# A change to a kernel

A Trainium2 kernel in raw Bass. Each change is traced through the code before it is run; then its result is given, and at the end why.

## The inputs

From the reference program:

~~~python
kernel_name = 'mk_cond_resid_d4_seqx_r4_10edf6'
~~~

The reference program's inputs, by name, type and shape:

~~~text
x: float32 [32, 64, 512]
itok_Bx257_0_4111: int32 [32, 257]
itok_B_37_3939: int32 [32]
itok_B_0_7: int32 [32]
itok_B_0_3: int32 [32]
itok_B_0_6: int32 [32]
L0_cond_Wq: float32 [512, 512]
L0_cond_Wk: float32 [256, 512]
L0_cond_Wv: float32 [256, 512]
L0_cond_Wo: float32 [512, 512]
L0_cond_q_norm_scale: float32 [64]
L0_cond_k_norm_scale: float32 [64]
L0_cond_k_blocks: float32 [4112, 4, 16, 64]
L0_cond_v_blocks: float32 [4112, 4, 16, 64]
L1_cond_weights: float32 [8, 64, 64]
L2_cond_W_base: float32 [512, 512]
L2_cond_Wt: float32 [512, 512]
L2_cond_A: float32 [4, 16, 512]
L2_cond_B_w: float32 [4, 512, 16]
L2_cond_Wp: float32 [512, 512]
L2_cond_scaling: float32 [4]
L3_cond_W: float32 [512, 512]
L3_cond_A: float32 [8, 16, 512]
L3_cond_Bm: float32 [8, 512, 16]
L3_cond_scalings: float32 [8]
~~~

## The kernel

This version passes the check below. Parts that the changes do not touch are left out, as marked.

~~~python
import concourse.bass as bass
from concourse import mybir
from contextlib import ExitStack
def paged_attention_mix_lora(nc, A):
    f32, fr = mybir.dt.float32, mybir.dt.float32r
    i32, u32 = mybir.dt.int32, mybir.dt.uint32
    ALU = mybir.AluOpType
    ACT = mybir.ActivationFunctionType
    AX = mybir.AxisListType
    NSEQ, NPAIR = 32, 16
    ROW = 516
    NROWS = 4112 * 16
    NSTEP = 128
    NB, NT = 5, 3
    BIG = 1e30
    EPS = 1e-6
    MAGIC = 12582912.0
    TWO_PI = (6.28125, 0.0019350051879882812, 3.0199159819e-07)
# ... lines 19 to 25 stand in the diff
        kn_d = nc.dram_tensor("kn_d", [2048, ROW], f32, kind="Internal").ap()
        ix_d = nc.dram_tensor("ix_d", [2, 32, 320], f32, kind="Internal").ap()
        g2_d = nc.dram_tensor("g2_d", [64, 512], f32, kind="Internal").ap()
        g3_d = nc.dram_tensor("g3_d", [128, 512], f32, kind="Internal").ap()
        e_d = nc.dram_tensor("e_d", [32, 128, 128], f32, kind="Internal").ap()
        class Area:
            def __init__(self, t, start, size):
                self.t, self.at, self.end = t, start, start + size
            def take(self, n):
                a, self.at = self.at, self.at + n
                assert self.at <= self.end, (self.at, self.end)
                return self.t[:, a:a + n]
        top, top_r = Area(M, 0, SIZE), Area(MR, 0, SIZE_R)
        def area(n, whole=top, views=2):
            a = whole.at
# ... lines 41 to 52 stand in the diff
        def v3(ap, a):
            return ap.rearrange("p (a b) -> p a b", a=a)
        def v4(ap, a, b):
            return ap.rearrange("p (a b c) -> p a b c", a=a, b=b)
# ... lines 57 to 71 stand in the diff
        sc23, eps = cst_a.take(2), cst_a.take(1)
        bm = cst_a.take(4)
# ... lines 74 to 79 stand in the diff
        TE = g_a.take(1024).rearrange("p (o e b) -> p o e b", o=16, e=2)
        TI = v3(g_a.take(96), 3)
        offt = v3(g_a.take(512), 16)
        v0, v4 = v3(g_a.take(512), 16), v3(g_a.take(512), 16)
        XA, XB = v3(g_a.take(192), 2), v3(g_a.take(192), 2)
        Xt = v3(g_a.take(176), 2)
        eq = v3(g_a.take(960), 6)
        junk = [g_a.take(96) for _ in range(6)]
# ... lines 88 to 94 left out
        s4, ridx = g_a.take(1).bitcast(i32), g_a.take(2).bitcast(u32)
# ... lines 96 to 101 left out
        WKVhl = [v3(r_a.take(2048), 4) for _ in range(2)]
        WQhl = [v3(r_a.take(2048), 4) for _ in range(2)]
        NX = 6
        xhl = [[v3(ar.take(512), 4) for _ in range(2)] for ar in (r_a, r_a, wo_b, wo_b, wo_b, wo_b)]
        xraw = [v3(x_a.take(512), 4) for _ in range(2)]
# ... lines 107 to 114 stand in the diff
        small = [[s_a.take(4) for _ in range(7)] for _ in range(2)]
        t_c.take(512)
        ang = t_c.take(512)
        U, K = v3(t_c.take(1024), 2), v3(t_c.take(1024), 2)
        p_c.take(2304)
        first = [p_c.take(512) for _ in range(4)]
        wtR, wptR, w3R, wbR = (v3(qn_b.take(2048), 4) for _ in range(4))
        split = [[c_b.take(512) for _ in range(4)] for _ in range(2)]
        a2t, b2t = v3(p_a.take(256), 4), v3(p_a.take(256), 4)
        a3t, g3 = v3(p_a.take(512), 4), p_a.take(512)
# ... lines 125 to 147 stand in the diff
        tabq = v3(p_b.take(128), 2)
        taq, tbq, smq = p_b.take(512), p_b.take(512), p_b.take(512)
        Gs = ring(p_b, 2, 512)
        xn = ring(p_b, 2, 512)
        Er = ring(p_b, 2, 256)
        osv = ring(p_b, 2, 512)
        sem = {n: ctx.enter_context(nc.semaphore("done_" + n)) for n in ("T", "A", "V", "G")}
        queue = {n: [] for n in ("T", "A", "V", "G", "S")}
        place = {n: {} for n in ("T", "A", "V", "G", "S")}
        now = [0.0]
        def job(eng, name, waits, fn, at=None):
            queue[eng].append((now[0] if at is None else at, name, waits, fn))
        class Transfers:
            def __init__(self, name):
                self.sem, self.n = ctx.enter_context(nc.semaphore(name)), 0
            def go(self, eng, waits, fn, at=None):
                self.n += 16
                queue[eng].append((now[0] if at is None else at, None, waits, lambda e, s=self.sem: fn(e).then_inc(s, 16)))
                return (self, self.n)
        def in_order():
            for eng, jobs in queue.items():
                jobs.sort(key=lambda j: j[0])
                for _, name, _, _ in jobs:
# ... lines 171 to 173 left out
        def emit(eng, e):
            seen = {}
            for _, name, waits, fn in queue[eng]:
# ... lines 177 to 181 left out
                ins = fn(e)
                if name is not None:
                    ins.then_inc(sem[eng], 1)
        def load(name, dst, src, waits=(), at=None):
            return Transfers(name).go("S", list(waits), lambda e: e.dma_start(dst, src), at)
        def copy(dst, src):
            return lambda e: e.activation(dst, src, ACT.Copy)
        def sub(dst, a, b):
            return lambda e: e.tensor_tensor(dst, a, b.bitcast(f32), ALU.subtract)
# ... lines 191 to 198 left out
        def mm(e, out, l, r, start, stop):
            return e.matmul(out, l, r, start=start, stop=stop)
        plan, clock = {}, 7.2
        for name in ("F2T KV0 G2T KV1 KV2 Q0 Q1 KV3 C0 Q2 KV4 C1 KV5 C2 Q3 KV6 C3 KV7 F3T Q4 KV8 H G2 Q5 KV9 F2tr Q6 KV10 turn "
                     "E0 E1 E2 E3 KV11 Q7 KV12 Q8 KV13 Q9 KV14 KV15 Q10 Q11 Q12 Q13 Q14 KT0 KT1 Q15 end").split():
            plan[name] = clock
# ... lines 205 to 212 stand in the diff
        ld_b2 = load("ld_b2", b2t, A["b2t"], at=-7)
        ld_wpt = load("ld_wpt", wptR, A["wpt"], at=-6)
        ld_w3 = load("ld_w3", w3R, A["w3t"], at=0)
        ld_wb = load("ld_wb", wbR, A["wb"], at=0)
        ld_a3 = load("ld_a3", a3t, A["a3t"], at=0)
        ld_g3 = load("ld_g3", g3, A["g3"], at=0)
        ld_sc = load("ld_sc", sc23, A["sc23"], at=0)
        ld_seq = load("ld_seq", seq[0:1, :], A["seq"], at=0)
        xld = [Transfers(f"ld_x{i}") for i in range(2)]
        ld_x = {}
        def load_x(j):
            ld_x[j] = xld[j % 2].go("S", [("V", ("xl", j - 2))] if j >= 2 else [("G", "ones")],
                                    lambda e: e.dma_start(xraw[j % 2], A["xT"][j]), (-18.1, -15, -5)[j] if j < 3 else plan[f"KV{j}"] - 14)
        for k in range(4):
            d = load(f"ld_wkv{k}", first[k], A["wkv"][:, k, :], at=-18 + 0.1 * k)
            job("A", ("wkvh", k), [d], copy(WKVhl[0][:, k, :], first[k]), 8.3 + 0.7 * k)
            job("GGVV"[k], ("wkvl", k), [("A", ("wkvh", k))], sub(WKVhl[1][:, k, :], first[k], WKVhl[0][:, k, :]), 8.5 + 0.9 * k)
        for k in range(4):
            d = load(f"ld_wq{k}", first[k], A["wq"][:, k, :], [("GGVV"[k], ("wkvl", k))], -4)
            job("A", ("wqh", k), [d], copy(WQhl[0][:, k, :], first[k]), (17.1, 17.15, 20, 20)[k])
            job("GGVV"[k], ("wql", k), [("A", ("wqh", k))], sub(WQhl[1][:, k, :], first[k], WQhl[0][:, k, :]),
# ... lines 234 to 241 left out
        job("V", "ridx", [("V", "s4")], tt(ridx, s4.to_broadcast([128, 2]), cR, ALU.add))
        rg = Transfers("rg")
        rg.go("G", [("V", "ridx")], lambda e: e.indirect_dma_start(
            R, None, A["tabw"], bass.IndirectOffsetOnAxis(ap=ridx[:, 0:1], axis=0)))
        got_R = rg.go("G", [], lambda e: e.indirect_dma_start(
            W5[0:32, :], None, A["tabw"], bass.IndirectOffsetOnAxis(ap=ridx[0:32, 1:2], axis=0)))
# ... lines 248 to 253 left out
        job("V", "thr", [], ts(thr, kvrow, -1.0, 256.0, ALU.mult, ALU.add))
        job("V", "posf", [ld_inv], ts(posf, kvp, tcol, None, ALU.add), 3.2)
        job("V", "bit", [("V", "an")], ts(bit, an, 1.0, None, ALU.min))
        job("V", "kvm", [("V", "krm")], lambda e: e.tensor_copy(kvm, krm))
        job("V", "nbit", [("V", "bit")], ts(nbit, bit, -1.0, 1.0, ALU.mult, ALU.add))
        kvb = kvm.unsqueeze(1).to_broadcast([128, 16, 32])
        job("V", "ang", [("V", "posf")], tt(ang.rearrange("p (j f) -> p j f", j=16),
                                            posf.unsqueeze(2).to_broadcast([128, 16, 32]),
                                            inv.unsqueeze(1).to_broadcast([128, 16, 32]), ALU.mult), 3.3)
        I2P = 0.15915494309189535
        job("V", "u0", [("V", "ang")], ts(U[:, 0, :], ang, I2P, None, ALU.mult), 3.9)
        job("V", "u1", [], ts(U[:, 1, :], ang, I2P, 0.25, ALU.mult, ALU.add), 4.2)
        job("V", "k0", [("V", "u1")], ts(K, U, MAGIC, None, ALU.add), 4.5)
# ... lines 267 to 269 left out
        job("V", "r1", [("V", "k1")], stt(U, K, -TWO_PI[0], ang.unsqueeze(1).to_broadcast([128, 2, 512]),
                                          ALU.mult, ALU.add), 5.7)
# ... lines 272 to 283 left out
        job("V", "Rf", [got_R], lambda e: e.tensor_copy(Rf, R))
        job("V", "W5f", [], lambda e: e.tensor_copy(W5f[0:32, :], W5[0:32, :]))
# ... lines 286 to 298 left out
        job("V", "Wb", [("T", "wrow")], lambda e: e.tensor_copy(Wb, bank[5][:, 0:160]))
# ... lines 300 to 305 left out
        greatest.free = {}
# ... lines 307 to 318 left out
        src, dst, width = XA, XB, 96
        prev = "X1"
        for n, s in enumerate((8, 4, 2, 1)):
# ... lines 322 to 327 left out
            src, dst = dst, src
# ... lines 329 to 336 left out
        def f2t(h):
            def fn(e):
                for k in (2 * h, 2 * h + 1):
                    i = mm(e, bank[7][0:64, :], a2t[:, k, :], wtR[:, k, :], k == 0, k == 3)
                return i
# ... lines 342 to 359 left out
        for k in range(4):
            now[0] = plan[f"C{k}"] - 5
            sp = split[k % 2]
            free = [("T", ("C", k - 2))] if k >= 2 else []
# ... lines 364 to 422 left out
        e_done = tabw.go("S", [("A", ("Fe", 3))], lambda e: e.dma_start(
# ... lines 424 to 433 left out
        def split_x(j):
            s = xhl[j % NX]
            t = (8.2, 11.7, 16.5)[j] if j < 3 else plan[f"KV{j}"] - 5
            free = [("T", ("Q", j - NX))] if j >= NX else []
            job("A", ("xh", j), [ld_x[j]] + free, copy(s[0], xraw[j % 2]), t)
            job("V", ("xl", j), [("A", ("xh", j))], sub(s[1], xraw[j % 2], s[0]), t + 0.6)
        def proj(j, W, b):
            def fn(e):
                s = xhl[j % NX]
                for k in range(4):
                    for n, (p, q) in enumerate(COMBOS):
                        i = mm(e, bank[b][:, :], s[p][:, k, :], W[q][:, k, :], k == 0 and n == 0, k == 3 and n == 2)
                return i
# ... lines 447 to 450 left out
        def newton(pre, n, t, u, ss, vv, rt, r0, na, nb, rr, scale, waits, free):
            job("A", (pre + "rt", n), waits + free + [("G", "eps")], lambda e: e.activation(rt, ss, ACT.Sqrt, bias=eps, scale=1.0 / 64), t + 0.7)
            job("V", (pre + "vv", n), waits + free, ts(vv, ss, 1.0 / 64, EPS, ALU.mult, ALU.add), u)
# ... lines 454 to 457 left out
        def tile_kv(j):
# ... lines 459 to 466 left out
            free = [("V", ("Ak", j - 2)), ("G", ("Bk", j - 2))] if before else []
# ... lines 468 to 483 left out
            job("V", ("s0", j), [("G", ("Bk", j)), ("V", ("Ak", j))] + ([("V", ("rmk", j - 1))] if j else []),
                tt(s4_[:, :, 0:32], a4[:, :, 0:32], b4[:, :, 32:64], ALU.add), t + 5.1)
            job("V", ("s1", j), [], tt(s4_[:, :, 32:64], a4[:, :, 32:64], b4[:, :, 0:32], ALU.add), t + 5.3)
            job("V", ("rmk", j), [("V", ("s1", j)), ("V", ("krr", j))] + wrote,
                tt(v3(row[:, 0:256], 4), s4_, rr.unsqueeze(2).to_broadcast([128, 4, 64]), ALU.mult), t + 5.6)
            kn_done[j] = knw[j % NROW].go("S", [("V", ("rmk", j)), ("A", ("evv", j)), ("G", ("ones", NROW - 1))],
                                    lambda e: e.dma_start(kn_d[128 * j:128 * j + 128, :], row), t + 7)
        def tile_q(j):
            t = plan[f"Q{j}"]
            b = 0 if j in (11, 13, 15) else 1
            free = [("A", ("evv", 15) if j == 11 else ("evq", j - 2 if j > 11 else j - 1))] if j else []
            job("T", ("Q", j), [("G", ("wql", 1)), ("V", ("wql", 3))] + free, proj(j, WQhl, b), t)
            job("A", ("evq", j), [("T", ("Q", j))] + ([("T", "G2"), ("G", ("P3l", 3))] if j >= 8 else [("T", "G2T")]), copy(qn[:, j, :], bank[b][:, :]), t + 2.7)
            job("A", ("sqq", j), [("A", ("evq", j))] + ([("V", ("ssq", j - 1))] if j else []),
                lambda e: e.activation(sqq, qn[:, j, :], ACT.Square), t + 2.7)
            job("V", ("ssq", j), [("A", ("sqq", j))],
                lambda e: e.tensor_reduce(SSQ[:, j, :], v3(sqq, 8), AX.X, ALU.add), t + 3.8)
        def norm_q(h):
            t = plan[f"Q{8 * h + 7}"] + 4.5
            half = slice(8 * h, 8 * h + 8)
            newton("q", h, t, 1012 if h else t, SSQ[:, half], *nq, RQ[:, half], -0.0625, [("V", ("ssq", 8 * h + 7))], [("V", ("qrr", 0))] if h else [])
        def rope_q(j, t, early=None, steps=(1, 1, 2.5, 2.5)):
            free = [("V", ("q1", j - 1))] if j else pre_end
            job("G", ("tabqA", j), [("A", "sin"), ("V", "scl2")] + free, table(tabq[:, 0], j, 0, sc4, 1), early or t)
# ... lines 508 to 511 left out
            job("V", ("Aq", j), [("G", ("tabqB", j)), ("A", ("evq", j))] + free, tt(a8, q8, bc(0), ALU.mult), t + steps[0])
            job("V", ("Bq", j), [], tt(b8, q8, bc(1), ALU.mult), t + steps[1])
            job("V", ("q0", j), [("V", ("Bq", j))] + ([("V", ("rmq", j - 1))] if j else []),
                tt(s8[:, :, 0:32], a8[:, :, 0:32], b8[:, :, 32:64], ALU.add), t + steps[2])
            job("V", ("q1", j), [], tt(s8[:, :, 32:64], a8[:, :, 32:64], b8[:, :, 0:32], ALU.add), t + steps[2])
            job("V", ("rmq", j), [("V", ("q1", j)), ("V", ("qrr", j // 8))],
# ... lines 518 to 529 left out
        def turn(e):
            b = bank[7]
            for n in range(4):
                w, c = n // 2, n % 2
                e.transpose(b[:, 32 * n:32 * n + 32], Y32[0:32, w, 128 * c:128 * c + 128], ident[0:32, 0:32])
            for h in range(2):
                i = mm(e, b[64 * h:64 * h + 64, 128:160], Y32[0:32, 1, 256:320], ident[0:32, 0:32], True, True)
            return i
        now[0] = plan["turn"]
# ... lines 539 to 553 stand in the diff
        def gather_new(b):
            for c in range(2):
                patched[b] = gs[b % NB].go("G", [cached[b], *kn_all],
# ... lines 557 to 567 stand in the diff
        for k in range(4):
            buf = (stage + [G[NB - 1][:, n, 0:512] for n in range(2)])[k]
            d = load(f"ld_wo{k}", buf, A["wo"][:, k, :], [e_done], plan["KV15"] + 10)
            job("A", ("woh", k), [d, ("T", ("Q", 15))], copy(WOhl[0][:, k, :], buf), 1016 + 2.5 * k)
# ... lines 572 to 579 stand in the diff
            job("G", ("z0", n), [], lambda e, n=n: e.memset(zT[n], 0.0), plan["KV15"] + 11)
        w1ld = [Transfers(f"w1ld{i}") for i in range(2)]
        eld = [Transfers(f"eld{i}") for i in range(2)]
        gld = [Transfers(f"gld{i}") for i in range(2)]
        xnld = [Transfers(f"xnld{i}") for i in range(2)]
        outs = [Transfers(f"outs{i}") for i in range(2)]
        w1_in, e_in, g_in, xn_in, out_of = {}, {}, {}, {}, {}
        def value(e, n, hi):
            return e.value_load(seq[0:1, n:n + 1], min_val=0, max_val=hi)
        def load_pair(j):
            s = j % 2
            xn_in[j] = xnld[s].go("S", pre_end + ([("V", ("x1", j - 2))] if j >= 2 else []),
                                  lambda e: e.dma_start(xn[s], A["xn"][128 * j:128 * j + 128, :]))
            for h in range(2):
                b = 2 * j + h
                def w1(e, b=b, h=h):
                    r = value(e, b, 7)
                    return e.dma_start(BD[s][64 * h:64 * h + 64, 64 * h:64 * h + 64],
                                       A["w1"][bass.ds(r, 1), :, :].rearrange("o c d -> (o c) d"))
                w1_in[j] = w1ld[s].go("S", [ld_seq, ("G", ("bd0", 1))] + ([("G", ("BDI", j - 2))] if j >= 2 else []), w1)
            for h in range(2):
                b = 2 * j + h
                def ge(e, b=b, h=h):
                    r2, r3 = value(e, 32 + b, 3), value(e, 64 + b, 7)
                    return e.dma_start(Er[s][:, 128 * h:128 * h + 128],
                                       e_d[bass.ds(r2 * 8 + r3, 1), :, :].rearrange("o p x -> (o p) x"))
                e_in[j] = eld[s].go("S", [("G", ("El", j - 2))] if j >= 2 else [e_done], ge)
                def g2(e, b=b, h=h):
                    r2 = value(e, 32 + b, 3)
                    return e.dma_start(Gs[s][32 * h:32 * h + 16, :],
                                       g2_d[bass.ds(r2 * 16, 16), :])
                def g3l(e, b=b, h=h):
                    r3 = value(e, 64 + b, 7)
                    return e.dma_start(Gs[s][32 * h + 16:32 * h + 32, :],
                                       g3_d[bass.ds(r3 * 16, 16), :])
                gld[s].go("S", [("T", ("x4", j - 2))] if j >= 2 else [], g2)
                g_in[j] = gld[s].go("S", [], g3l)
        def add_eye(j):
            s = j % 2
            job("G", ("BDI", j), [w1_in[j]] + ([("T", ("L1", j - 2))] if j >= 2 else []),
                tt(BDI[s], BD[s], ident, ALU.add))
            er = Er[s].rearrange("p (s k r) -> p s k r", s=2, k=4)
            job("A", ("Eh", j), [e_in[j]] + ([("T", ("z", j - 2))] if j >= 2 else [("T", ("Q", 15))]), copy(Es[s][:, 0], er))
            job("G", ("El", j), [("A", ("Eh", j))], sub(Es[s][:, 1], er, Es[s][:, 0]))
        def mask(b, at=None):
# ... lines 625 to 645 stand in the diff
                for c in range(4):
# ... lines 647 to 696 stand in the diff
            j = b // 2
            def fn(e):
                for p in range(2):
                    i = e.transpose(bank[7][:, 128 * p:128 * p + 128], osb[b % 2][:, 128 * p:128 * p + 128], ident)
                return i
            job("T", ("oT", b), [("V", ("on", b))] + before, fn)
            src = bank[7][:, 0:256].rearrange("p (c t) -> p c t", c=4)
            h, l = (oT[j % 2][:, n, :, 64 * (b % 2):64 * (b % 2) + 64] for n in range(2))
            job("A", ("oTh", b), [("T", ("oT", b))] + ([("T", ("Wo", j - 2))] if j >= 2 else []), copy(h, src))
            job("V", ("oTl", b), [("A", ("oTh", b))], sub(l, src, h))
        def outproj(j, part):
            def fn(e):
                for k in (0, 1) if part == 0 else (2, 3):
                    for n, (x, y) in enumerate(COMBOS):
                        i = mm(e, bank[6][:, :], oT[j % 2][:, x, k, :], WOhl[y][:, k, :],
                               k == 0 and n == 0, k == 3 and n == 2)
                return i
            name = ("Woa", j) if part == 0 else ("Wo", j)
            waits = [("V", ("oTl", 2 * j + 1)), ("V", ("wol", 3))] + ([("A", ("out", j - 1))] if j else [("V", "Hb"), ("A", "F2s")])
            job("T", name, waits if part == 0 else [], fn)
            if part:
                job("V", ("x1", j), [("T", ("Wo", j)), xn_in[j]] + ([("T", ("L1", j - 1))] if j else []),
                    tt(x1, bank[6][:, :], xn[j % 2], ALU.add))
        def mixtok(j, before):
            def fn(e):
                for c in range(4):
                    i = mm(e, bank[7][:, 128 * c:128 * c + 128], x1[:, 128 * c:128 * c + 128], BDI[j % 2], True, True)
                return i
            job("T", ("L1", j), [("V", ("x1", j)), ("G", ("BDI", j))] + before, fn)
            src = v3(bank[7][:, :], 4)
            job("A", ("x2h", j), [("T", ("L1", j))] + ([("T", ("x4b", j - 1))] if j else []), copy(x2T[0], src))
            job("V", ("x2l", j), [("A", ("x2h", j))], sub(x2T[1], src, x2T[0]))
        def lowrank(j):
            s = j % 2
            def fn(e):
                for h in range(2):
                    for k in range(4):
                        for n, (x, y) in enumerate(COMBOS):
                            i = mm(e, bank[7][0:32, 64 * h:64 + 64 * h], Es[s][:, x, h, k, :],
                                   x2T[y][:, k, 64 * h:64 * h + 64], k == 0 and n == 0, k == 3 and n == 2)
                return i
            job("T", ("z", j), [("V", ("x2l", j)), ("G", ("El", j))], fn)
            for h in range(2):
                job("A", (f"zc{h}", j), [("T", ("z", j)), ("G", ("z0", 1))] + ([("T", ("x4", j - 2))] if j >= 2 else []),
                    copy(zT[s][32 * h:32 * h + 32, 64 * h:64 * h + 64], bank[7][0:32, 64 * h:64 * h + 64]))
        def final(j, part):
            s = j % 2
            def fn(e):
                if part < 2:
                    for k in (0, 1) if part == 0 else (2, 3):
                        for n, (x, y) in enumerate(COMBOS):
                            i = mm(e, bank[6][:, :], x2T[x][:, k, :], Chl[y][:, k, :], k == 0 and n == 0, False)
                else:
                    i = mm(e, bank[6][:, :], zT[s][0:64, :], Gs[s][0:64, :], False, True)
                return i
            name = (("x4a", j), ("x4b", j), ("x4", j))[part]
            waits = ([("V", ("x2l", j)), ("V", ("Cl", 3))], [], [("A", ("zc1", j)), g_in[j]])[part]
            job("T", name, waits, fn)
            if part == 2:
                job("A", ("out", j), [("T", ("x4", j))] + ([out_of[j - 2]] if j >= 2 else [("V", ("wol", 3))]),
                    copy(osv[s], bank[6][:, :]))
                out_of[j] = outs[s].go("S", [("A", ("out", j))],
                                       lambda e: e.dma_start(A["out"][128 * j:128 * j + 128, :], osv[s]))
        for b in range(3):
            mask(b, plan["KV15"] + 1 + 2 * b)
        now[0] = plan["KV15"] + 10
        gather_new(0)
# ... lines 764 to 772 stand in the diff
        load_pair(0)
        load_pair(1)
        keysT(0, 0, plan["KT0"])
        keysT(0, 1, plan["KT1"])
        queriesT(0, [("V", "idxN")], plan["end"])
        keysT(1, 0, 1006)
        keysT(1, 1, 1008)
        for i in range(-2, NSTEP + 14):
# ... lines 781 to 783 left out
            if g == 0 and 1 <= b <= NSEQ:
                normed(b - 1)
            if i + 2 < NSTEP:
                scores(i + 2)
            if 0 <= i + 1 < NSTEP:
                probsT(i + 1)
            if i + 2 < NSTEP:
                softmax(i + 2)
            if i >= 0:
                jp = j - 1
                if k == 1 and 0 <= jp < NPAIR:
                    headsT(2 * jp + 1, [("V", ("oTl", 2 * jp))])
                if g == 0 and 1 <= b and b + 1 < NSEQ:
                    keysT(b + 1, 0)
                if g == 1 and 1 <= b and b + 1 < NSEQ:
                    keysT(b + 1, 1)
                if k == 0 and 0 <= jp - 1 < NPAIR:
                    final(jp - 1, 2)
                    if jp + 1 < NPAIR:
                        load_pair(jp + 1)
                if k == 1 and 0 <= jp < NPAIR:
                    add_eye(jp)
# ... lines 806 to 812 stand in the diff
                    mixtok(jp, [("V", ("oTl", 2 * jp + 1))])
                if k == 5 and 0 <= jp < NPAIR:
                    lowrank(jp)
                if k == 6 and 0 <= jp < NPAIR:
                    final(jp, 0)
# ... lines 818 to 824 stand in the diff
                    if b >= 1 and b + 2 < NSEQ:
                        mask(b + 2)
                    if 1 <= b and b + NB - 1 < NSEQ:
# ... lines 828 to 837 stand in the diff
            @block.sync
            def _(e):
                emit("S", e)
                for t, n in closing:
                    e.wait_ge(t.sem, n)
            @block.tensor
            def _(e):
                emit("T", e)
            @block.scalar
            def _(e):
                emit("A", e)
            @block.vector
            def _(e):
                emit("V", e)
            @block.gpsimd
            def _(e):
                emit("G", e)
    return place, queue
_INV = [0x3f800000, 0x3f3ff911, 0x3f0ff59a, 0x3ed7e89b, 0x3ea1e89b, 0x3e72d423, 0x3e361887, 0x3e088d77,
        0x3dcccccd, 0x3d99940d, 0x3d6655c2, 0x3d2cba15, 0x3d0186e3, 0x3cc2434f, 0x3c91ad39, 0x3c5a7bf2,
# ... lines 858 to 871 stand in the diff
def _layout(np, x, tables, lens, subj, a2, a3, p):
    def rows(w):
        return np.ascontiguousarray(w.reshape(4, 128, -1).transpose(1, 0, 2))
    def heads(w):
        return w.reshape(2, 2, 2, 64, 512).transpose(0, 2, 1, 3, 4).reshape(512, 512)
    c, r = _constants(np)
    i32 = np.int32
    ii = np.concatenate([np.tile(lens, 4)[:, None], np.broadcast_to(r, (128, 2)), np.tile([[8, 4, 2, 1]], (128, 1)),
                         np.tile(lens[None, :], (128, 1)), np.repeat(lens.reshape(16, 2).T, 64, axis=0),
                         np.zeros((128, 1))], 1).astype(i32)
    padded = np.pad(tables, ((0, 0), (16, 8)))
    n = 4112 * 16
    cache = np.ones((n, 516), np.float32)
    cache[:, 0:256] = p["k_blocks"].transpose(0, 2, 1, 3).reshape(n, 256)
    cache[:, 256:].reshape(n, 4, 65)[:, :, 0:64] = p["v_blocks"].transpose(0, 2, 1, 3).reshape(n, 4, 64)
    sc = np.zeros((128, 2), np.float32)
    sc[:64, 0], sc[:, 1] = np.repeat(p["scaling"], 16), np.repeat(p["scalings"], 16)
    return {
        "ii": ii, "cst": c, "scl": np.concatenate([p["q_norm_scale"], p["k_norm_scale"]])[None, :],
        "seq": np.concatenate([subj, a2, a3]).astype(i32)[None, :],
        "tabw": np.stack([padded[:, n:n + 276] for n in range(6)], 2).reshape(-1, 6),
        "cache": cache,
        "xT": np.ascontiguousarray(x.reshape(16, 128, 4, 128).transpose(0, 3, 2, 1)),
        "xn": x.reshape(2048, 512),
        "wkv": rows(np.concatenate([p["Wk"], p["Wv"]]).T), "wq": rows(heads(p["Wq"]).T),
        "wo": rows(heads(np.ascontiguousarray(p["Wo"].T))),
# ... lines 898 to 900 left out
        "g3": np.ascontiguousarray(p["Bm"].transpose(0, 2, 1)).reshape(128, 512), "sc23": sc,
    }
def kernel(x, itok_Bx257_0_4111, itok_B_37_3939, itok_B_0_7, itok_B_0_3, itok_B_0_6, **rest):
    import numpy as np
# ... lines 905 to 907 left out
    for k, v in rest.items():
        name = k.split("_cond_")[1]
        p[{"A": "A2" if k.startswith("L2") else "A3"}.get(name, name)] = np.asarray(v)
    arrays = _layout(np, np.asarray(x), np.asarray(itok_Bx257_0_4111), np.asarray(itok_B_37_3939),
                     np.asarray(itok_B_0_7), np.asarray(itok_B_0_3), np.asarray(itok_B_0_6), p)
# ... lines 913 to 916 left out
    aps["out"] = nc.dram_tensor("out", (2048, 512), mybir.dt.float32, kind="ExternalOutput").ap()
    paged_attention_mix_lora(nc, aps)
    r = run_bass_kernel_spmd(nc, [{"in_" + n: np.ascontiguousarray(a) for n, a in arrays.items()}], core_ids=[0])
    return r.results[0]["out"].reshape(32, 64, 512)
~~~

## The check

Each version is built for the chip and then run in the instruction-level simulator with its race detector on. The run must end, and the outputs must be finite and agree with the reference within bounds. A version can fail by a data race, a semaphore race, a deadlock, NaN or inf, wrong values, a read of memory that it has not written, or a refusal by the build. The simulator fills memory that was never written with NaN and refuses most reads of bytes that still belong to an earlier tile.

## Change 1, to the kernel above

~~~diff
--- before.py
+++ after.py
@@ -19,7 +19,7 @@
     COMBOS = ((0, 0), (0, 1), (1, 0))
     ctx = ExitStack()
     with ctx:
-        SIZE, SIZE_R = 30344, 18432
+        SIZE, SIZE_R = 30096, 18432
         M = ctx.enter_context(nc.sbuf_tensor("M", [128, SIZE], f32))
         MR = ctx.enter_context(nc.sbuf_tensor("MR", [128, SIZE_R], fr))
         bank = [ctx.enter_context(nc.psum_tensor(f"bank{i}", [128, 512], f32)) for i in range(8)]
@@ -41,12 +41,12 @@
             whole.take(n)
             return [Area(whole.t, a, n) for _ in range(views)]
         qn_a, qn_b = area(8192)
-        cst_a, _ = area(2760)
+        cst_a, _ = area(2892)
         g_a, g_b = area(NB * 1032 + NT * 516)
-        x_a, x_b = area(1024)
+        x_a, x_b = area(1152)
         t_a, t_b, t_c = area(5136, views=3)
         s_a, s_b = area(768)
-        p_a, p_b, p_c = area(5600, views=3)
+        p_a, p_b, p_c = area(5248, views=3)
         c_a, c_b = area(4096, top_r)
         wo_a, wo_b = area(4096, top_r)
         r_a, r_b = area(4096 + 4096 + 2048, top_r)
@@ -57,15 +57,15 @@
         qn = v3(qn_a.take(8192), 16)
         Chl = [v3(c_a.take(2048), 4) for _ in range(2)]
         WOhl = [v3(wo_a.take(2048), 4) for _ in range(2)]
-        cst = cst_a.take(492)
-        ident, ub = cst[:, 0:128], cst[:, 128:448]
-        inv, tcol, sgn = cst[:, 448:480], cst[:, 480:481], cst[:, 484:488]
-        blk = cst[0:64, 488:492]
+        cst = cst_a.take(556)
+        ident, ub = cst[:, 0:128], cst[:, 128:512]
+        inv, tcol, sgn = cst[:, 512:544], cst[:, 544:545], cst[:, 548:552]
+        blk = cst[0:64, 552:556]
         cs = cst_a.take(1024).rearrange("p (c j f) -> p c j f", c=2, j=16)
         sclA, sclB = cst_a.take(128), cst_a.take(128)
         idxC = v3(cst_a.take(64).bitcast(u32), 2)
         idxW = v3(cst_a.take(64).bitcast(u32), 2)
-        idxN = cst_a.take(16).bitcast(u32)
+        idxN = cst_a.take(32).bitcast(u32)
         thr = cst_a.take(32)
         seq = cst_a.take(96).bitcast(i32)
         ii = cst_a.take(56).bitcast(i32)
@@ -74,6 +74,7 @@
         ones = cst_a.take(128)
         RQ = v3(cst_a.take(128), 16)
         SSQ = v3(cst_a.take(128), 16)
+        nq = [v3(cst_a.take(64), 8) for _ in range(5)]
         G = [v3(g_b.take(1032), 2) for _ in range(NB)]
         N = [g_b.take(516) for _ in range(NT)]
         ES = M[:, g_b.at - 4096:g_b.at].rearrange("p (c k r) -> p c k r", c=32, k=4)
@@ -107,8 +108,7 @@
         kk = [t_a.take(256) for _ in range(2)]
         ta, tb = [t_a.take(256) for _ in range(2)], [t_a.take(256) for _ in range(2)]
         sm, sqk, sqq = t_a.take(256), t_a.take(256), t_a.take(512)
-        nq = [v3(t_a.take(64), 8) for _ in range(5)]
-        t_a.take(192)
+        t_a.take(512)
         NROW = 4
         rows = [t_a.take(516) for _ in range(NROW)]
         tabk = [v3(s_a.take(128), 2) for _ in range(2)]
@@ -125,23 +125,23 @@
         F2T, G2T = p_a.take(512), v3(p_a.take(256), 4)
         Hb, F2s = v3(p_a.take(512), 4), p_a.take(256)
         F3T, Gt = p_a.take(512), p_a.take(512)
-        p_a.take(480)
+        p_a.take(128)
         stage = [p_a.take(512) for _ in range(2)]
         F2v = F2s.rearrange("p (k e r) -> p k e r", k=4, e=4)
         def ring(ar, n, size, f=lambda ap: ap):
             return [f(ar.take(size)) for _ in range(n)]
-        KT = ring(r_b, 2, 1280, lambda ap: ap.rearrange("p (h g s) -> p h g s", h=2, g=2))
+        KT = ring(r_b, 2, 1280, lambda ap: ap.rearrange("p (g s) -> p g s", g=4))
         oT = ring(r_b, 2, 1024, lambda ap: ap.rearrange("p (h c t) -> p h c t", h=2, c=4))
-        qT = ring(r_b, 2, 1024, lambda ap: ap.rearrange("p (h b c t) -> p h b c t", h=2, b=2, c=4))
+        qT = ring(r_b, 2, 1536, lambda ap: ap.rearrange("p (h b c t) -> p h b c t", h=3, b=2, c=4))
         x2T = [v3(r_b.take(512), 4) for _ in range(2)]
         Es = ring(r_b, 2, 512, lambda ap: ap.rearrange("p (h s k r) -> p h s k r", h=2, s=2, k=4))
-        PTs = ring(t_b, 3, 384)
-        P = ring(t_b, 3, 384)
+        PTs = ring(t_b, 2, 640)
+        P = t_b.take(1280)
         rec, mn, _ = t_b.take(8), t_b.take(8), t_b.take(240)
         osb = ring(t_b, 2, 256)
         Sm = ring(t_b, 3, 320)
         x1 = t_b.take(512)
-        Mb = ring(x_b, 3, 320)
+        Mb = ring(x_b, 3, 384)
         zT = ring(s_b, 2, 128)
         BD = ring(s_b, 2, 128)
         BDI = ring(s_b, 2, 128)
@@ -205,8 +205,8 @@
             clock += {"F2T": 5.4, "G2T": 1.7, "F3T": 3.4, "G2": 3.4, "H": 0.9, "F2tr": 0.3, "turn": 0.4, "KT0": 0.6, "KT1": 0.6}.get(
                 name, 1.7 if name[0] == "E" else 2.6)
         ld_ii = load("ld_ii", ii, A["ii"], at=-20)
-        ld_inv = load("ld_inv", cst[:, 448:492], A["cst"][:, 448:492], at=-18.5)
-        ld_cst = load("ld_cst", cst[:, 0:448], A["cst"][:, 0:448], at=-18.15)
+        ld_inv = load("ld_inv", cst[:, 512:556], A["cst"][:, 512:556], at=-18.5)
+        ld_cst = load("ld_cst", cst[:, 0:512], A["cst"][:, 0:512], at=-18.15)
         ld_scl = load("ld_scl", sclA, A["scl"].partition_broadcast(128), at=-8)
         ld_a2 = load("ld_a2", a2t, A["a2t"], at=-18.3)
         ld_wt = [load(f"ld_wt{n}", wtR[:, 2 * n:2 * n + 2, :], A["wt"][:, 2 * n:2 * n + 2, :], at=-18.2) for n in range(2)]
@@ -539,15 +539,14 @@
         job("T", "turn", [back, ("V", "gt2")], turn)
         job("V", "idxC", [("T", "turn")], lambda e: e.tensor_copy(idxC, v3(bank[7][:, 0:64], 2)))
         job("V", "idxW", [], lambda e: e.tensor_copy(idxW, v3(bank[7][:, 64:128], 2)))
-        job("V", "idxN0", [], lambda e: e.tensor_copy(idxN[0:64, :], bank[7][0:64, 128:160:2]))
-        job("V", "idxN", [], lambda e: e.tensor_copy(idxN[64:128, :], bank[7][64:128, 129:160:2]))
+        job("V", "idxN", [], lambda e: e.tensor_copy(idxN, bank[7][:, 128:160]))
         kn_all = [kn_done[j] for j in range(16 - NROW, 16)]
         gs = [Transfers(f"gather{i}") for i in range(NB)]
         tsem = [Transfers(f"tail{i}") for i in range(NT)]
         cached, patched, tailed = {}, {}, {}
         def gather_cache(b):
             for c in range(2):
-                cached[b] = gs[b % NB].go("G", ([("V", "idxN"), ("T", "turn")] if b < 2 else [e_done] + [("V", ("wol", 3))] * (b == NB - 1)) + ([("T", ("PV", 4 * (b - NB) + 3))] if b >= NB else []),
+                cached[b] = gs[b % NB].go("G", ([("V", "idxN"), ("T", "turn")] if b < 2 else [e_done] + [("V", ("wol", 3))] * (b == NB - 1)) + ([("T", ("PV", 2 * (b - NB) + 1))] if b >= NB else []),
                                           lambda e, c=c: e.indirect_dma_start(
                     G[b % NB][:, c, :], None, A["cache"], bass.IndirectOffsetOnAxis(ap=idxC[:, c, b:b + 1], axis=0),
                     bounds_check=NROWS - 1, oob_is_err=False))
@@ -557,11 +556,16 @@
                                            lambda e, c=c: e.indirect_dma_start(
                     G[b % NB][:, c, :], None, kn_d, bass.IndirectOffsetOnAxis(ap=idxW[:, c, b:b + 1], axis=0),
                     bounds_check=2047, oob_is_err=False))
-        def gather_tail(j):
-            tailed[j] = tsem[j % NT].go("G", [e_done, *kn_all] + ([("T", ("PV", 8 * (j - NT) + 7))] if j >= NT else []),
+        def gather_tail(b, at=None):
+            n = N[b % NT]
+            tailed[b] = tsem[b % NT].go("G", [e_done, *kn_all] + ([("T", ("PV", 2 * (b - NT) + 1))] if b >= NT else []),
                                         lambda e: e.indirect_dma_start(
-                N[j % NT], None, kn_d, bass.IndirectOffsetOnAxis(ap=idxN[:, j:j + 1], axis=0),
+                n, None, kn_d, bass.IndirectOffsetOnAxis(ap=idxN[:, b:b + 1], axis=0),
                 bounds_check=2047, oob_is_err=False))
+        def zero_tail(b, at=None):
+            v = N[b % NT][:, 256:516].rearrange("p (c e d) -> p c e d", c=2, e=2)
+            job("V", ("zero0", b), [tailed[b]], lambda e: e.memset(v[0:64, :, 1, :], 0.0), at)
+            job("V", ("zero", b), [], lambda e: e.memset(v[64:128, :, 0, :], 0.0), at)
         for b in range(NB):
             now[0] = (plan["turn"] + 2, plan["turn"] + 6, plan["KV15"] + 5.5, 1000, 1026)[b]
             gather_cache(b)
@@ -572,8 +576,6 @@
             job("V", ("wol", k), [("A", ("woh", k))], sub(WOhl[1][:, k, :], buf, WOhl[0][:, k, :]), 1017 + 2.5 * k)
         now[0] = plan["KV15"] + 9.5
         end1 = [("V", ("rmk", 15)), *kn_all]
-        for n in range(3):
-            job("G", ("pad", n), end1 + [("V", ("ssq", 15))], lambda e, n=n: e.memset(P[n][:, 320:384], 0.0), 1003)
         for n in range(2):
             job("G", ("bd0", n), end1, lambda e, n=n: e.memset(BD[n], 0.0), plan["KV15"] + 11)
         for n in range(2):
@@ -625,21 +627,25 @@
             job("G", ("mask", b), [("V", ("min", 4 * (b - 3) + 3))] if b >= 3 else [("V", ("xl", 15))],
                 ts(Mb[b % 3], ub, thr[:, b:b + 1], BIG, ALU.is_lt, ALU.mult), at)
         def keysT(b, gp, at=None):
-            sl, j, r = b % NB, b // 2, 64 * (b % 2)
+            sl = b % NB
             n = 2 * b + gp
             o = bank[5 if n == 1 else 4]
             def fn(e):
                 c0 = 128 * gp
                 for c in range(2):
-                    e.transpose(o[:, 128 * c:128 * c + 128], G[sl][:, c, c0:c0 + 128], ident)
-                return e.transpose(o[:, 256:320], N[j % NT][r:r + 64, c0:c0 + 128], ident[r:r + 64, r:r + 64])
+                    e.transpose(o[:, 64 + 128 * c:192 + 128 * c], G[sl][:, c, c0:c0 + 128], ident)
+                for c in (0, 320):
+                    i = e.transpose(o[:, c:c + 64], N[b % NT][0:64, c0:c0 + 128], ident[0:64, 0:64])
+                return i
             free = [("A", ("Ee", 2)), ("A", ("Ee", 3))][n:n + 1] or [
-                ("V", ("qTl", n // 4)) if n >= 4 and n % 4 == 0 else ("V", ("KTl", n - 1))]
-            job("T", ("KT", n), [patched[b], tailed[j]] + free, fn, at)
-            h, l = KT[b % 2][:, 0, gp, :], KT[b % 2][:, 1, gp, :]
-            job("A", ("KTh", n), [("T", ("KT", n))] + ([("T", ("S", 4 * b - 5))] if b >= 2 else []),
-                copy(h, o[:, 0:320]), at and at + 0.6)
-            job("V", ("KTl", n), [("A", ("KTh", n))], sub(l, o[:, 0:320], h), at and at + 1)
+                ("V", ("qTl1", n // 4)) if n >= 4 and n % 4 == 0 else ("V", ("KTl1", n - 1))]
+            job("T", ("KT", n), [patched[b], tailed[b]] + free, fn, at)
+            for h in range(2):
+                k, s = KT[b % 2][:, 2 * gp + h, :], o[64 * h:64 * h + 64, 64 - 64 * h:384 - 64 * h]
+                hi, lo = k[64 * h:64 * h + 64], k[64 - 64 * h:128 - 64 * h]
+                job("A", (f"KTh{h}", n), [("T", ("KT", n))] + ([("T", ("S", 4 * b - 5))] if b >= 2 else []),
+                    copy(hi, s), at and at + 0.6)
+                job("V", (f"KTl{h}", n), [("A", (f"KTh{h}", n))], sub(lo, s, hi), at and at + 1)
         def queriesT(j, before, at=None):
             o = bank[4 if j else 7]
             def fn(e):
@@ -647,50 +653,62 @@
                     i = e.transpose(o[:, 128 * c:128 * c + 128], qn[:, j, 128 * c:128 * c + 128], ident)
                 return i
             job("T", ("qT", j), [("V", ("rmq", j))] + before, fn, at)
-            src = o[:, :].rearrange("p (c b t) -> p c b t", c=4, b=2)
-            h, l = (qT[j % 2][:, n].rearrange("p b c t -> p c b t") for n in range(2))
-            job("A", ("qTh", j), [("T", ("qT", j))] + ([("T", ("S", 8 * j - 9))] if j >= 2 else []), copy(h, src), at and at + 0.05)
-            job("V", ("qTl", j), [("A", ("qTh", j))], sub(l, src, h), at and at + 0.1)
+            src = o[:, :].rearrange("p (c b t) -> p b c t", c=4, b=2)
+            free = [("T", ("S", 8 * j - 9))] if j >= 2 else []
+            for n in range(2):
+                r, x = slice(64 * n, 64 * n + 64), slice(64 - 64 * n, 128 - 64 * n)
+                q = qT[j % 2]
+                job("A", (f"qTh{n}", j), [("T", ("qT", j))] + free, copy(q[r, n], src[r]), at and at + 0.05)
+                job("A", (f"qTx{n}", j), [], copy(q[x, n], src[r]), at and at + 0.06)
+                job("V", (f"qTl{n}", j), [("A", (f"qTx{n}", j))], sub(q[r, 2], src[r], q[r, n]), at and at + 0.1)
         def scores(i):
             b, g = i // 4, i % 4
-            j, gp, r = b // 2, g // 2, 64 * (g % 2)
-            def fn(e):
-                for n, (x, y) in enumerate(COMBOS):
-                    q = qT[j % 2][r:r + 64, x, b % 2, 2 * gp:2 * gp + 2, :].rearrange("p c t -> p (c t)")
-                    m = mm(e, bank[i % 2][:, 0:320], q, KT[b % 2][r:r + 64, y, gp, :], n == 0, n == 2)
-                return m
-            job("T", ("S", i), [("V", ("KTl", 2 * b + gp)), ("V", ("qTl", j))] +
+            j, gp, h = b // 2, g // 2, g % 2
+            r = slice(64 * h, 64 * h + 64)
+            odd = 64 - 64 * h
+            def fn(e):
+                q = [qT[j % 2][:, x, b % 2, 2 * gp:2 * gp + 2, :].rearrange("p c t -> p (c t)") for x in (h, 2)]
+                k = KT[b % 2][:, g, :]
+                mm(e, bank[i % 2][:, 0:320], q[0], k, True, False)
+                return mm(e, bank[i % 2][:, 0:320], q[1][r], k[r], False, True)
+            job("T", ("S", i), [("V", ("KTl1", 2 * b + gp)), ("V", ("qTl1", j)), ("A", ("qTx1", j))] +
                 ([("V", ("min", i - 2))] if i >= 2 else [("A", ("evq", 15)), ("A", ("evv", 15))]), fn)
             job("V", ("min", i), [("T", ("S", i)), ("G", ("mask", b))] + [("A", ("exp", i - 3)) if i >= 3 else ("V", ("ssq", 15))],
-                lambda e: e.tensor_tensor_reduce(Sm[i % 3], bank[i % 2][:, 0:320], Mb[b % 3], 1.0, 3e38, ALU.add, ALU.min,
-                                                 mn[:, i % 8:i % 8 + 1]))
+                lambda e: e.tensor_tensor_reduce(Sm[i % 3], bank[i % 2][:, 0:320], Mb[b % 3][:, odd:odd + 320], 1.0, 3e38,
+                                                 ALU.add, ALU.min, mn[:, i % 8:i % 8 + 1]))
         def softmax(i):
-            job("A", ("exp", i), [("V", ("min", i))] + ([("T", ("PT", i - 3))] if i >= 3 else [("T", ("Q", 15))]),
-                lambda e: e.activation(P[i % 3][:, 0:320], Sm[i % 3], ACT.Exp, bias=mn[:, i % 8:i % 8 + 1], scale=-1.0))
+            s = 320 * (i % 4)
+            job("A", ("exp", i), [("V", ("min", i))] + ([("T", ("PT", i - 4 | 1))] if i >= 4 else [("T", ("Q", 15))]),
+                lambda e: e.activation(P[:, s:s + 320], Sm[i % 3], ACT.Exp, bias=mn[:, i % 8:i % 8 + 1], scale=-1.0))
         def probsT(i):
-            odd = (i // 4) % 2
-            def fn(e):
-                o, p = bank[2 + i % 2], P[i % 3]
-                e.transpose(o[:, 0:128], p[:, 0:128], ident)
-                e.transpose(o[:, 128:256], p[:, 128:256], ident)
-                at = 192 if odd else 256
-                return e.transpose(o[:, 256:384], p[:, at:at + 128], ident)
-            job("T", ("PT", i), [("A", ("exp", i)), ("G", ("pad", 2))] + ([("A", ("PTe", i - 2))] if i >= 2 else [("A", ("Ee", 1))]), fn)
-            job("A", ("PTe", i), [("T", ("PT", i))] + ([("T", ("PV", i - 3))] if i >= 3 else []),
-                copy(PTs[i % 3], bank[2 + i % 2][:, 0:384]))
-        def values(i):
-            b, g = i // 4, i % 4
-            sl, j, r = b % NB, b // 2, 64 * (b % 2)
-            def fn(e):
-                o, p, c0 = bank[5][:, 65 * g:65 * g + 65], PTs[i % 3], 256 + 65 * g
-                for c in range(2):
-                    mm(e, o, p[:, 128 * c:128 * c + 128], G[sl][:, c, c0:c0 + 65], c == 0, False)
-                return mm(e, o, p[r:r + 64, 256:384], N[j % NT][r:r + 64, c0:c0 + 65], False, True)
-            job("T", ("PV", i), [("A", ("PTe", i))] + ([("V", ("on", b - 1))] if b else [("V", ("KTl", 1))]), fn)
+            h, u = i % 2, i // 2
+            s = 640 * (u % 2)
+            o = bank[2 + h]
+            n = 384 if h else 256
+            def fn(e):
+                for c, x in enumerate((384, 512, 256) if h else (0, 128)):
+                    m = e.transpose(o[:, 128 * c:128 * c + 128], P[:, s + x:s + x + 128], ident)
+                return m
+            job("T", ("PT", i), [("A", ("exp", i))] + ([("A", ("PTe", i - 2))] if i >= 2 else [("A", ("Ee", 1))]), fn)
+            job("A", ("PTe", i), [("T", ("PT", i))] + ([("T", ("PV", u - 2))] if u >= 2 else []),
+                copy(PTs[u % 2][:, 256 * h:256 * h + n], o[:, 0:n]))
+        def values(u):
+            b, gp = u // 2, u % 2
+            sl = b % NB
+            def fn(e):
+                p, c0 = PTs[u % 2], 256 + 130 * gp
+                o = bank[5][:, 130 * gp:130 * gp + 130]
+                mm(e, o, p[:, 512:640], N[b % NT][:, c0:c0 + 130], True, False)
+                for h in range(2):
+                    for c in range(2):
+                        m = mm(e, o[:, 65 * h:65 * h + 65], p[:, 256 * h + 128 * c:256 * h + 128 * c + 128],
+                               G[sl][:, c, c0 + 65 * h:c0 + 65 * h + 65], False, h + c == 2)
+                return m
+            job("T", ("PV", u), [("A", ("PTe", 2 * u + 1)), ("V", ("zero", b))] + ([("V", ("on", b - 1))] if b else [("V", ("KTl1", 1))]), fn)
         def normed(b):
             o = bank[5][:, 0:260].rearrange("p (g d) -> p g d", g=4)
             rc = rec[:, 4 * (b % 2):4 * (b % 2) + 4]
-            job("V", ("rec", b), [("T", ("PV", 4 * b + 3))] + ([("V", ("on", b - 2))] if b >= 2 else [("V", ("qrr", 1))]), lambda e: e.reciprocal(rc, o[:, :, 64]))
+            job("V", ("rec", b), [("T", ("PV", 2 * b + 1))] + ([("V", ("on", b - 2))] if b >= 2 else [("V", ("qrr", 1))]), lambda e: e.reciprocal(rc, o[:, :, 64]))
             job("V", ("on", b), [("V", ("rec", b))] + ([("T", ("oT", b - 2))] if b >= 2 else []),
                 tt(v3(osb[b % 2], 4), o[:, :, 0:64], rc.unsqueeze(2).to_broadcast([128, 4, 64]), ALU.mult))
         def headsT(b, before):
@@ -764,9 +782,12 @@
         gather_tail(0)
         gather_new(1)
         now[0] = 1000
+        gather_tail(1)
         gather_new(2)
-        gather_tail(1)
+        gather_tail(2)
         gather_new(3)
+        for b in range(3):
+            zero_tail(b, (1001, 1003, 1013)[b])
         now[0] = 1027
         gather_new(4)
         now[0] = 1000
@@ -806,7 +827,7 @@
                 if k == 2 and 0 <= jp < NPAIR:
                     outproj(jp, 0)
                 if k == 2 and j + 1 < NPAIR:
-                    queriesT(j + 1, [("V", ("KTl", 4 * j + 3))])
+                    queriesT(j + 1, [("V", ("KTl1", 4 * j + 3))])
                 if k == 3 and 0 <= jp < NPAIR:
                     outproj(jp, 1)
                 if k == 4 and 0 <= jp < NPAIR:
@@ -818,7 +839,7 @@
                 if k == 7 and 0 <= jp < NPAIR:
                     final(jp, 1)
                 if k == 7 and j < NPAIR:
-                    headsT(2 * j, [("A", ("zc1", jp))] if jp >= 0 else [("V", ("qTl", 0))])
+                    headsT(2 * j, [("A", ("zc1", jp))] if jp >= 0 else [("V", ("qTl1", 0))])
                 if k == 6 and j + EARLY < NPAIR:
                     rope_q(j + EARLY, now[0], None, (0.5, 1, 3, 10.5))
                 if g == 0 and b < NSEQ:
@@ -828,10 +849,13 @@
                         gather_cache(b + NB - 1)
                     if 2 <= b and b + NB - 2 < NSEQ:
                         gather_new(b + NB - 2)
-                    if b % 2 == 0 and 2 <= b and b // 2 + 1 < NPAIR:
-                        gather_tail(b // 2 + 1)
-            if 0 <= i < NSTEP:
-                values(i)
+                if 1 <= b and b + 2 < NSEQ:
+                    if g == 0:
+                        gather_tail(b + 2)
+                    if g == 3:
+                        zero_tail(b + 2)
+            if 0 <= i < NSTEP and g % 2:
+                values(i // 2)
         closing = [(t, t.n) for t in (bounce, tabw, *knw, *outs)]
         in_order()
         with nc.Block() as block:
@@ -858,14 +882,14 @@
         0x3c23d70a, 0x3bf5b9b0, 0x3bb8449c, 0x3b8a2e77, 0x3b4f3e38, 0x3b1b690d, 0x3ae91528, 0x3aaec98e,
         0x3a83126f, 0x3a44948c, 0x3a136a16, 0x39dd1725, 0x39a5cb60, 0x3978a815, 0x393a7753, 0x390bd472]
 def _constants(np):
-    c = np.zeros((128, 492), np.float32)
+    c = np.zeros((128, 556), np.float32)
     c[:, 0:128] = np.eye(128)
-    t, u = np.arange(128)[:, None] % 64, np.arange(320)[None, :]
-    c[:, 128:448] = np.where((u > t) & (u <= t + 256), u, -1e9)
-    c[:, 448:480] = np.array(_INV, np.uint32).view(np.float32)
-    c[:, 480] = np.arange(128) % 64
-    c[:, 484:488] = [1, -1, 1, -1]
-    c[:64, 488:492] = np.arange(64)[:, None] // 16 == np.arange(4)[None, :]
+    t, u = np.arange(128)[:, None] % 64, np.arange(-64, 320)[None, :] % 320
+    c[:, 128:512] = np.where((u > t) & (u <= t + 256), u, -1e9)
+    c[:, 512:544] = np.array(_INV, np.uint32).view(np.float32)
+    c[:, 544] = np.arange(128) % 64
+    c[:, 548:552] = [1, -1, 1, -1]
+    c[:64, 552:556] = np.arange(64)[:, None] // 16 == np.arange(4)[None, :]
     p = np.arange(128)
     r = np.stack([(p % 32) * 276 + 5 * (p // 32), (p % 32) * 276 + 16], 1)
     return c, r
~~~

### Trace

1. The diff, in order.
   - SIZE falls to 30096; the cst, x and p areas are resized.
   - cst grows to 556, with a 384-wide `ub`; `idxN` becomes 32 wide.
   - `nq` moves from t_a to cst_a.
   - The pad before `stage` shrinks to 128.
   - KT becomes four groups and qT three planes. PTs becomes 2x640, P one 1280 strip, Mb 384 wide.
   - `idxN` is copied in one instruction.
   - Tails are gathered per sequence, and `zero_tail` is new on V.
   - The `pad` memsets go.
   - keysT, queriesT, scores, softmax, probsT, values and normed's wait are rewritten.
   - Loop calls and `_constants` follow.

2. Space. 8192+2892+6708+1152+5136+768+5248 = 30096 exactly. With 18432 in MR that is 194112 bytes per partition, inside about 208 KiB.
   - cst_a takes 556+1024+256+128+32+32+96+56 = 2180, then 7, then 384, then nq 320: 2891 of 2892.
   - p_a: 4096+128+1024 = 5248. p_b: 1664+1024+1024+512+1024 = 5248.
   - t_b ends at 4800 of 5136. r_b: 2560+2048+3072+1024+1024 = 9728 of 10240.

   All fit.

3. Does the smaller pad make `stage` collide? `stage[0]` is now p 4224..4736, while `first[3]` is 3840..4352, so 128 columns newly overlap. `ld_wo0` waits `e_done`, hence A `("Fe", 3)`. The producer lines of Fe are left out, but the plan places E3 after Q0 on the tensor queue, and Q0 waits `("V", ("wql", 3))`, the last reader of `first[3]`. Matmuls complete in program order, so the printed plan orders it. osv now coincides with stage; the first two `out` jobs wait `("V", ("wol", 3))`.

4. Do moved t_b buffers meet old tenants?
   - Sm is 3328..4288 and osb[1] is 3072..3328, both over `rows`. V `min(0)` waits S(0), which needs KT, which needs `patched[0]`, which waited `kn_all`. Every rows read is done by then, and `on(1)` is later still on V.
   - P is 1280..2560, over tb[1], sm, sqk and sqq. exp(0) waits min(0), which waits `("V", ("ssq", 15))` and the same kn chain.
   - nq for the second half of norm_q has left this area, so it meets nothing.

5. MR moves: Es is 8704..9728, over xhl[0] and xhl[1]. `Eh` waits `("T", ("Q", 15))`, which follows every xhl read on T. x2T, 7680..8704, is written much later. qT, 4608..7680, covers WQhl; its first write follows the qT(0) transpose, placed at `end` after Q15. KT covers only WKVhl, whose last reader KV15 precedes KT0.

6. Layout of keys and mask. The transposes fill bank columns 0:64 with N, 64:320 with the cache and 320:384 with N again. For h=0, s is 64:384, cache then new. For h=1, s is 0:320, new then cache. `np.arange(-64, 320) % 320` gives 256..319, then 0..319. h=0 reads Mb from 64 and h=1 from 0, matching both orders.

7. Score algebra. KT rows 64h.. hold the high part, the other half the low part. Plane h of qT holds qhi in both halves (`qTh`, `qTx`), so the K=128 matmul yields qhi·khi + qhi·klo. The second adds qlo·khi from `q[1][r], k[r]`. These are the three COMBOS. S waits KTl1, qTl1 and qTx1, which come after every writer. The recycling waits are right: S(4b-5) ends sequence b-2 and S(8j-9) ends pair j-2.

8. Can ScalarE and VectorE collide in one PSUM bank? V KTl0 reads partitions 0:64 of the bank while A KTh1 may read 64:128. The Trainium skill's PSUM page says two engines collide per bank and 32-partition quadrant, and that different quadrants of one bank run clean. For queries, `qTl{n}` waits `qTx{n}`, so A has left that half before V enters. Outputs to the opposite half are legal: one SBUF input, 64-row shift, as `zc` already shifts 0 to 32.

9. Probabilities. Even i writes P at s+0..320, odd i at s+320..640. Odd order is new at 320:384, cache at 384:640. The transpose of 256:384 therefore gives even-new in rows 0:64 and odd-new in rows 64:128. PTs columns are even cache 0:256, odd cache 256:512, new 512:640, as values reads. exp(4) waits PT(1), since `i - 4 | 1` is (i-4)|1; exp(7) waits PT(3); exp(127) waits PT(123). Each is queued earlier. PTe waits PV(u-2), which frees the same PTs slot.

10. values. The first matmul starts over 130 columns and the other four accumulate inside them. Starting gp=1 clears the bank's written bits, not data, by the skill's PSUM rules, and gp=0 is complete by then, so its sums survive. N must be block-diagonal: `zero_tail` clears e=1 in rows 0:64 and e=0 in rows 64:128. Rows 64:128 hold the same tail because turn fills both halves of 128:160 with all 32 columns, and idxN copies them. PV waits `("zero", b)`, the second of two V memsets.

11. Slots and semaphores of N. Tails 0,1,2 are issued first; b=1 issues 3, b=15 issues 17, b=29 issues 31. Tail 3 waits PV(1), queued at i=3, before i=4. PV(1) waits zero(0), which waited tailed[0], so no later increment can fill an earlier wait on tsem[0]. keysT(b+1) uses a tail issued at least one sequence earlier, and its reads (columns 0:256) do not touch the zeroed columns.

12. Could V stall forever in `zero0`? zero(b+2) is queued at i=4b+3 and needs a gather waiting on PV(2b-1), queued at 4b-1. The initial zeros at 1001, 1003 and 1013 wait gathers queued at or before 1000, which need only e_done, kn_all and earlier caches. No cycle appears in the printed queues; the lines setting the loop's time are left out.

13. Removed names: `pad` had PT as its printed consumer, and that wait goes too; P has no unwritten columns any more. Bank 4 and 5 handovers use KTl1 and qTl1, the last readers on V, each after A's reads.

14. Forecast: a pass. The riskiest access is A and V reading one PSUM bank at once in keysT, closed by `o[64 * h:64 * h + 64, ...]`, which keeps them in different quadrants. Next is stage over `first[3]`, closed by the `[e_done]` wait through the plan's order.

Verdict before the run: it passes the check (chance of passing: 80 in 100).

### Result

The version passed the check.

## Why change 1 passed

A near version failed with a data race:

~~~text
RaceCondition: Single-core race (core 0)
WRITE(M) without proper synchronization with prior op WRITE(M) which is DVE instruction #497, but this WRITE is only synchronized with DVE instructions through #494.
Prior Instruction I-7742 : DVE TENSOR_TENSOR_REDUCE_ADD_MIN wait:S[done_T]>=58 out=[dt.float32@M_set+22780:[[29964, 128], [1, 320]], dt.float32@M_set+21382:[[29964, 128], [1, 1]]] in=[dt.float32@bank0_set:[[512, 128], [1, 320]], dt.float32@M_set+17724:[[29964, 128], [1, 320]], 300000000000000000000000000000000000000, 1] isa_opcode=174 verify=True op_name=TENSOR_TENSOR_REDUCE_ADD_MIN rd1_en=True subdim=0 shape=CustomDveShape.TTSS imm2=0.0 row=2 perf_max=0 stateful=False 
[cut]
~~~

From that version to this one:

~~~diff
--- before.py
+++ after.py
@@ -20,5 +20,5 @@
     ctx = ExitStack()
     with ctx:
-        SIZE, SIZE_R = 29964, 18432
+        SIZE, SIZE_R = 30096, 18432
         M = ctx.enter_context(nc.sbuf_tensor("M", [128, SIZE], f32))
         MR = ctx.enter_context(nc.sbuf_tensor("MR", [128, SIZE_R], fr))
@@ -42,5 +42,5 @@
             return [Area(whole.t, a, n) for _ in range(views)]
         qn_a, qn_b = area(8192)
-        cst_a, _ = area(2760)
+        cst_a, _ = area(2892)
         g_a, g_b = area(NB * 1032 + NT * 516)
         x_a, x_b = area(1152)
@@ -75,4 +75,5 @@
         RQ = v3(cst_a.take(128), 16)
         SSQ = v3(cst_a.take(128), 16)
+        nq = [v3(cst_a.take(64), 8) for _ in range(5)]
         G = [v3(g_b.take(1032), 2) for _ in range(NB)]
         N = [g_b.take(516) for _ in range(NT)]
@@ -108,6 +109,5 @@
         ta, tb = [t_a.take(256) for _ in range(2)], [t_a.take(256) for _ in range(2)]
         sm, sqk, sqq = t_a.take(256), t_a.take(256), t_a.take(512)
-        nq = [v3(t_a.take(64), 8) for _ in range(5)]
-        t_a.take(192)
+        t_a.take(512)
         NROW = 4
         rows = [t_a.take(516) for _ in range(NROW)]
@@ -703,5 +703,5 @@
                     for c in range(2):
                         m = mm(e, o[:, 65 * h:65 * h + 65], p[:, 256 * h + 128 * c:256 * h + 128 * c + 128],
-                               G[sl][:, c, c0 + 65 * h:c0 + 65 * h + 65], False, c == 1)
+                               G[sl][:, c, c0 + 65 * h:c0 + 65 * h + 65], False, h + c == 2)
                 return m
             job("T", ("PV", u), [("A", ("PTe", 2 * u + 1)), ("V", ("zero", b))] + ([("V", ("on", b - 1))] if b else [("V", ("KTl1", 1))]), fn)
~~~

The tightest spot is the minimum buffer `mn`. Change 1 enlarges `PTs` and `P`, so `rec` and `mn` start 2560 and 2568 columns into the t area, where `nq[0]` used to lie. The line that keeps this right is `nq = [v3(cst_a.take(64), 8) for _ in range(5)]`, with `t_a.take(512)` leaving columns 2560..3072 without a tenant in `t_a`; `K` of `t_c` still covers them.

In the near version t starts at 8192+2760+6708+1152 = 18812, so `nq[0]` was 21372..21436. The message's prior instruction writes 22780 (`Sm[2]`) and 21382 (`mn` column 2), reading bank 0 and `Mb[0]` from column 64: this is `("min", 2)`. Its `mn` column lies inside `nq[0]`. The message does not print the second writer. It is likely `("qvv", 1)`, queued on V at 1012, whose printed waits name nothing as late as #497. The message shows that here the later write needed a wait or an explicit drain covering the earlier write; if the second writer is `qvv`, that holds on the same engine too.

Before Change 1 `mn` sat at 2312..2320, clear of `nq` and over `sqq`, which `("V", ("ssq", 15))` guarded. `osb` lay over `nq`, guarded by `("V", ("qrr", 1))` on `rec`.

On a chip. No chip run of this version is shown, and a pass in the simulator leaves that open.

The trace in hindsight. Step 4 decided the near version's race: nq "has left this area, so it meets nothing". That is the fact that matters for the race, but the step never placed `rec` and `mn` at 2560..2576, so it did not say which new tenant the move protects; the riskiest access named in step 14 was a different one. Steps 3 and 12 rested on left-out lines (Fe and the E matmuls; the loop's times), and step 11 relied on the left-out definition of the loop's `b`. The pass settles those doubts for the simulator only.

To carry over. When scratch rings in overlaid views of one area are resized, recompute the offset of every small buffer behind them, and check that each old tenant still written late is waited for, even by the same engine.
